# A change to a kernel

A Trainium2 kernel in Tile for eight cores. Each change is traced through the code before it is run; then its result is given, and at the end why.

## The inputs

From the reference program:

~~~python
kernel_name = 'mk_decoder_postln_d1_seqx_r8_268561'
~~~

The reference program's inputs, by name, type and shape, before any split over the cores:

~~~text
x: bfloat16 [16, 128, 256]
ctx_2048: bfloat16 [16, 128, 256]
L0_attn_Wq: bfloat16 [256, 256]
L0_attn_bq: bfloat16 [256]
L0_attn_Wk: bfloat16 [64, 256]
L0_attn_bk: bfloat16 [64]
L0_attn_Wv: bfloat16 [64, 256]
L0_attn_bv: bfloat16 [64]
L0_attn_Wo: bfloat16 [256, 256]
L0_attn_bo: bfloat16 [256]
L0_attn_q_gain: bfloat16 [16]
L0_xattn_time_decay: bfloat16 [256]
L0_xattn_time_first: bfloat16 [256]
L0_ffn_up_weight: bfloat16 [1024, 256]
L0_ffn_down_weight: bfloat16 [256, 1024]
L0_ffn_up_scale: bfloat16 [1024]
L0_ffn_down_scale: bfloat16 [256]
L0_ffn_output_scale: bfloat16 [1]
~~~

## The kernel

This version passes the check below. Lines that stand in the diff are not repeated here, as marked.

~~~python
import numpy as np
import ml_dtypes
from concourse import mybir
BF = mybir.dt.bfloat16
F32 = mybir.dt.float32
ALU = mybir.AluOpType
ACTF = mybir.ActivationFunctionType
AX = mybir.AxisListType
BIG = -1.0e30
NEG = -1.0e38
def input_shard_spec():
    s = ("core_a", "core_b", "hbm")
    return {"x": (s, None, None), "ctx_2048": (s, None, None)}
def _consts():
    bf = ml_dtypes.bfloat16
    p = np.arange(128)
    inv = 1.0 / 10000.0 ** (np.arange(0, 16, 2, dtype=np.float32) / 16)
    fr = np.outer(p.astype(np.float32), inv).astype(np.float32)
    cos, sin = np.cos(fr), np.sin(fr)
    rope = np.zeros((128, 2, 20, 16), np.float32)
    rope[:, 0, :, :8] = cos[:, None]
# ... lines 22 to 37 stand in the diff
            sel[pp * 4 + 2 * gp + 1, pp * 2 + gp, 64:128] = 1.0
# ... lines 39 to 48 stand in the diff
    out = outs[0]
    cst = {k: nc.inline_tensor(v, name="c_" + k) for k, v in _consts().items()}
    V, S, G, T = nc.vector, nc.scalar, nc.gpsimd, nc.tensor
    ld, la, lg = nc.sync.dma_start, nc.scalar.dma_start, nc.gpsimd.dma_start
# ... lines 53 to 59 stand in the diff
        wkv = cp.tile([128, 256], BF, name="wkv")
        wo = cp.tile([128, 2, 256], BF, name="wo")
        up = cp.tile([128, 8, 256], BF, name="up")
        dn = cp.tile([128, 2, 1024], BF, name="dn")
        rope = cp.tile([128, 2, 20, 16], BF, name="rope")
        sel = cp.tile([128, 12, 128], BF, name="sel")
        brow = cp.tile([128, 640], BF, name="brow")
        rows = cp.tile([4, 128], BF, name="rows")
        gain = cp.tile([128, 16], BF, name="gain")
        usb = cp.tile([128, 1024], BF, name="usb")
# ... lines 70 to 112 stand in the diff
            V.memset(va[b][64:128, :, 1, 16:17], 1.0)
            V.memset(vb[b][:, :, 16:17], 1.0)
        xT = [cp.tile([128, 2, 192], BF, name=f"xT{b}") for b in range(2)]
        wT = cp.tile([128, 2, 384], BF, name="wT")
# ... lines 117 to 134 stand in the diff
            T.matmul(pq[:, 0:384], lhsT=xT[b][:, 1, 64:192], rhs=wT[:, 1, :], start=False, stop=False)
            T.matmul(pq[:, 0:384], lhsT=ones[:], rhs=brow[:, 0:384], start=False, stop=False)
# ... lines 137 to 191 stand in the diff
            pa_ = ps.tile([128, 2, 4, 64], F32, tag="sc", name="pa_")
            for p in range(2):
                T.matmul(pa_[:, p], lhsT=qT[b][:, 0, 2 * p:2 * p + 2, :], rhs=ka[b][:], start=True, stop=True)
            V.tensor_reduce(out=nm[b][:, 0, 0:8].rearrange("p (a g) -> p a g", a=2), in_=pa_[:], axis=AX.X,
                            op=ALU.max, negate=True)
            for p in range(2):
                pb_ = ps.tile([128, 4, 128], F32, tag="sc", name="pb_")
                T.matmul(pb_[:], lhsT=qT[b][:, 1, 2 * p:2 * p + 2, :], rhs=kb[b][:], start=True, stop=True)
                V.tensor_reduce(out=nm[b][:, 1, 4 * p:4 * p + 4], in_=pb_[:], axis=AX.X, op=ALU.max, negate=True)
        def softmax_av(b):
# ... lines 202 to 208 stand in the diff
            po = ps.tile([128, 2, 2, 4, 17], F32, tag="acc", name="po")
            pst = ps.tile([128, 2, 4, 64], F32, tag="st", name="pst")
            for gp in range(2):
                T.matmul(pst[:, gp], lhsT=ka[b][:, 2 * gp:2 * gp + 2, :], rhs=qT[b][:, 0],
                         start=(gp == 0), stop=False)
            for gp in range(2):
                for p in range(2):
                    T.matmul(pst[:, gp, 2 * p:2 * p + 2, :], lhsT=sel[:, p * 2 + gp, :], rhs=mts[0][:],
# ... lines 217 to 226 stand in the diff
                    T.matmul(pst[:, i], lhsT=kb[b][:, 2 * gp + i, :], rhs=qT[b][:, 1],
                             start=(i == 0), stop=False)
                for i in range(2):
# ... lines 230 to 240 stand in the diff
            V.reciprocal(out=rec[:], in_=pov[:, :, 16])
            on = wk.tile([128, 2, 128], BF, name="on")
            V.tensor_mul(out=on[:].rearrange("q c (h d) -> q (c h) d", d=16), in0=pov[:, :, 0:16],
# ... lines 244 to 258 stand in the diff
        def prep_up():
            for t in range(2):
# ... lines 261 to 270 stand in the diff
                pt = ps.tile([128, 2, 256], BF, tag="tp", name="pt")
# ... lines 272 to 298 stand in the diff
                G.memset(wneg[:, t, 127:128], NEG)
        def prep_wo():
            wop = cp.tile([128, 2, 2, 128], BF, name="wop")
            for e in range(2):
                for a in range(2):
                    G.tensor_copy(out=wop[:, e, :, a * 64:a * 64 + 64].rearrange("p x (g d) -> p x g d", g=4),
                                  in_=wo[:, e, :].rearrange("p (g a x d) -> p a x g d", g=4, a=2, x=2)[:, a])
# ... lines 306 to 312 stand in the diff
        ab = [cp.tile([128, 2, 258], BF, name=f"ab{b}") for b in range(2)]
        for b in range(2):
            G.memset(z[b][:, 0:1], NEG)
            G.memset(ab[b][:, :, 0:2], 0.0)
        def wkv_layer(b):
# ... lines 318 to 371 stand in the diff
            for hh in range(2):
                ph = ps.tile([128, 4, 128], F32, tag=("sc", "st")[hh], name="ph")
                for i in range(4):
                    h = hh * 4 + i
# ... lines 376 to 401 stand in the diff
                incs.append(cc_.remote_dma_broadcast_einops(every[b][:], mine[b][:], remote_sem=cc_.sems[b],
                                                            repeat="R p f -> S p R f"))
            for b in range(2):
                cc_.wait_inc(cc_.sems[b], incs[b], acquire=[every[b][:]])
        for b in range(2):
            for h in range(2):
                (nc.sync, nc.scalar)[h].dma_start(
                    out=out[:].rearrange("(r b) p d -> b p r d", b=2)[b, :, 4 * h:4 * h + 4, :],
                    in_=every[b][:, 4 * h:4 * h + 4, :])
~~~

## The check

Each version is built for the chip and then run in the instruction-level simulator with its race detector on. The run must end, and the outputs must be finite and agree with the reference within bounds. A version can fail by a data race, a semaphore race, a deadlock, NaN or inf, wrong values, a read of memory that it has not written, or a refusal by the build. The simulator fills memory that was never written with NaN and refuses most reads of bytes that still belong to an earlier tile. Tile gives a tile its slot at its first write; tiles of one tag take their slots in the order in which the code first writes them, while other ready work may be reordered; a deadlock over slots is found when the kernel is built.

## Change 1, to the kernel above

~~~diff
--- before.py
+++ after.py
@@ -22,16 +22,13 @@
     rope[:, 0, :, 8:] = cos[:, None]
     rope[:, 1, :, :8] = sin[:, None]
     rope[:, 1, :, 8:] = -sin[:, None]
-    ident = np.eye(128, dtype=np.float32)
+    rope[:, :, 16:20] *= 4.0
     r = np.arange(64)
-    tail = np.zeros((128, 1088), np.float32)
-    for blk in range(8):
-        if blk < 4:
-            c = ((p[:, None] % 64) == r[None]).astype(np.float32)
-        else:
-            c = np.where((p[:, None] % 64) > r[None], BIG, 0.0)
-        tail[:, blk * 128 + 64:blk * 128 + 128] = c
-    sel = np.zeros((128, 12, 128), np.float32)
+    im = np.zeros((128, 256), np.float32)
+    im[:, 0:128] = np.eye(128)
+    im[:, 128:192] = (p[:, None] % 64) == r[None]
+    im[:, 192:256] = np.where((p[:, None] % 64) > r[None], BIG, 0.0)
+    sel = np.zeros((8, 12, 128), np.float32)
     for pp in range(2):
         for gp in range(2):
             sel[pp * 4 + 2 * gp, pp * 2 + gp, 0:64] = 1.0
@@ -39,10 +36,9 @@
         for g in range(4):
             sel[pp * 4 + g, 4 + pp * 4 + g, :] = 1.0
     return {
-        "ident": ident.astype(bf),
+        "im": im.astype(bf),
         "rope": rope.reshape(128, 640).astype(bf),
-        "tail": tail.astype(bf),
-        "sel": sel.reshape(128, 1536).astype(bf),
+        "sel": sel.reshape(8, 1536).astype(bf),
     }
 def kernel(tc, ins, outs):
     nc = tc.nc
@@ -53,7 +49,8 @@
     inp = {k: v[:] for k, v in ins.items()}
     with tc.sbuf_pool(name="cp", bufs=1) as cp, tc.sbuf_pool(name="wk", bufs=2) as wk, \
             tc.psum_pool(name="ps", bufs=2) as ps:
-        ident = cp.tile([128, 128], BF, name="ident")
+        im = cp.tile([128, 256], BF, name="im")
+        ident = im[:, 0:128]
         xt = cp.tile([128, 2, 256], BF, name="xt")
         ct = cp.tile([128, 2, 256], BF, name="ct")
         wq = cp.tile([128, 2, 256], BF, name="wq")
@@ -70,43 +67,43 @@
         dsb = cp.tile([128, 256], BF, name="dsb")
         osb = cp.tile([128, 1], BF, name="osb")
         tk = [cp.tile([128, 1088], BF, name=f"tk{b}") for b in range(2)]
-        G.memset(brow[:], 0.0)
+        V.memset(brow[:], 0.0)
         ld(out=xt[:], in_=inp["x"].rearrange("b p d -> p b d"))
         la(out=wq[:], in_=inp["L0_attn_Wq"].rearrange("(t p) d -> p t d", p=128))
-        ld(out=ident[:], in_=cst["ident"][:])
+        ld(out=im[:], in_=cst["im"][:])
         la(out=wkv[0:64, :], in_=inp["L0_attn_Wk"])
         ld(out=wkv[64:128, :], in_=inp["L0_attn_Wv"])
+        S.preload_act_table_set("natural_log_exp_and_others")
         lg(out=brow[0:1, 0:256], in_=inp["L0_attn_bq"].unsqueeze(0))
         lg(out=brow[0:1, 256:320], in_=inp["L0_attn_bk"].unsqueeze(0))
         lg(out=brow[0:1, 320:384], in_=inp["L0_attn_bv"].unsqueeze(0))
+        lg(out=gain[:], in_=inp["L0_attn_q_gain"].partition_broadcast(128))
         ld(out=rope[:].rearrange("p a h d -> p (a h d)"), in_=cst["rope"][:])
-        ld(out=gain[:], in_=inp["L0_attn_q_gain"].partition_broadcast(128))
-        for b in range(2):
-            ld(out=tk[b][:], in_=cst["tail"][:])
-        ld(out=sel[:].rearrange("p a k -> p (a k)"), in_=cst["sel"][:])
         ld(out=up[:], in_=inp["L0_ffn_up_weight"].rearrange("(t p) d -> p t d", p=128))
-        lg(out=brow[0:1, 384:640], in_=inp["L0_attn_bo"].unsqueeze(0))
+        ld(out=usb[:], in_=inp["L0_ffn_up_scale"].partition_broadcast(128))
         ld(out=wo[:], in_=inp["L0_attn_Wo"].rearrange("(t p) d -> p t d", p=128))
         ld(out=dn[:], in_=inp["L0_ffn_down_weight"].rearrange("(t p) d -> p t d", p=128))
         ld(out=ct[:], in_=inp["ctx_2048"].rearrange("b p d -> p b d"))
-        ld(out=rows[0:2, :], in_=inp["L0_xattn_time_decay"].rearrange("(a p) -> a p", p=128))
-        ld(out=rows[2:4, :], in_=inp["L0_xattn_time_first"].rearrange("(a p) -> a p", p=128))
-        ld(out=usb[:], in_=inp["L0_ffn_up_scale"].partition_broadcast(128))
         ld(out=dsb[:], in_=inp["L0_ffn_down_scale"].partition_broadcast(128))
-        ld(out=osb[:], in_=inp["L0_ffn_output_scale"].partition_broadcast(128))
+        lg(out=osb[:], in_=inp["L0_ffn_output_scale"].partition_broadcast(128))
         ones = cp.tile([128, 128], BF, name="ones")
         V.memset(ones[:], 1.0)
-        mhalf = cp.tile([128, 1], F32, name="mhalf")
-        V.memset(mhalf[:], -0.5)
-        epsq = cp.tile([128, 1], F32, name="epsq")
-        V.memset(epsq[:], 1.1920929e-07)
+        eps = cp.tile([128, 2], F32, name="eps")
+        V.memset(eps[:, 0:1], 16 * 1.1920929e-07)
+        V.memset(eps[:, 1:2], 1e-5)
         nm = [cp.tile([128, 2, 128], BF, name=f"nm{b}") for b in range(2)]
         ka = [cp.tile([128, 4, 64], BF, name=f"ka{b}") for b in range(2)]
         kb = [cp.tile([128, 4, 128], BF, name=f"kb{b}") for b in range(2)]
         va = [cp.tile([128, 2, 2, 17], BF, name=f"va{b}") for b in range(2)]
         vb = [cp.tile([128, 4, 17], BF, name=f"vb{b}") for b in range(2)]
+        V.memset(sel[:], 0.0)
+        lg(out=sel[0:8].rearrange("p a k -> p (a k)"), in_=cst["sel"][:])
+        lg(out=brow[0:1, 384:640], in_=inp["L0_attn_bo"].unsqueeze(0))
+        lg(out=rows[0:2, :], in_=inp["L0_xattn_time_decay"].rearrange("(a p) -> a p", p=128))
+        lg(out=rows[2:4, :], in_=inp["L0_xattn_time_first"].rearrange("(a p) -> a p", p=128))
         for b in range(2):
             V.memset(nm[b][:], 0.0)
+            V.memset(tk[b][:, 512:1088], 0.0)
             V.memset(kb[b][64:128, :, 0:64], 0.0)
             V.memset(va[b][:], 0.0)
             V.memset(va[b][0:64, :, 0, 16:17], 1.0)
@@ -117,18 +114,21 @@
         for b in range(2):
             pt = ps.tile([128, 2, 128], BF, tag="tp", name="pt")
             for t in range(2):
-                T.transpose(pt[:, t, :], xt[:, b, t * 128:(t + 1) * 128], ident[:])
+                T.transpose(pt[:, t, :], xt[:, b, t * 128:(t + 1) * 128], ident)
             V.tensor_copy(out=xT[b][:, :, 64:192], in_=pt[:])
             V.tensor_copy(out=xT[b][:, :, 0:64], in_=pt[:, :, 0:64])
         for t in range(2):
             pt = ps.tile([128, 384], BF, tag=("sc", "st")[t], name="pt")
             for e in range(2):
-                T.transpose(pt[:, e * 128:(e + 1) * 128], wq[:, e, t * 128:(t + 1) * 128], ident[:])
-            T.transpose(pt[:, 256:384], wkv[:, t * 128:(t + 1) * 128], ident[:])
+                T.transpose(pt[:, e * 128:(e + 1) * 128], wq[:, e, t * 128:(t + 1) * 128], ident)
+            T.transpose(pt[:, 256:384], wkv[:, t * 128:(t + 1) * 128], ident)
             S.copy(out=wT[:, t, :], in_=pt[:])
+        for b in range(2):
+            for c in range(2):
+                V.tensor_copy(out=tk[b][:, c * 512:c * 512 + 512].rearrange("p (j x) -> p j x", x=128)[:, :, 64:128],
+                              in_=im[:, 128 + c * 64:192 + c * 64].unsqueeze(1).to_broadcast([128, 4, 64]))
         qkb = [cp.tile([128, 20, 16], BF, name=f"qkb{b}") for b in range(2)]
-        rr = cp.tile([128, 2, 20], F32, name="rr")
-        ss = cp.tile([128, 2, 20], F32, name="ss")
+        pqs = []
         for b in range(2):
             pq = ps.tile([128, 448], F32, tag="acc", name="pq")
             T.matmul(pq[:, 0:384], lhsT=xT[b][:, 0, 64:192], rhs=wT[:, 0, :], start=True, stop=False)
@@ -137,55 +137,64 @@
             for t in range(2):
                 T.matmul(pq[:, 384:448], lhsT=xT[b][:, t, 0:128], rhs=wT[:, t, 320:384], start=False, stop=False)
             T.matmul(pq[:, 384:448], lhsT=ones[:], rhs=brow[:, 320:384], start=False, stop=True)
+            pqs.append(pq)
+        def head_norm(b):
+            pq = pqs[b]
+            V.tensor_copy(out=qkb[b][:].rearrange("p h d -> p (h d)"), in_=pq[:, 0:320])
             sq = wk.tile([128, 320], F32, name="sq")
+            ss = wk.tile([128, 20], F32, name="ss")
+            rr = wk.tile([128, 20], F32, name="rr")
             S.activation(out=sq[:], in_=pq[:, 0:320], func=ACTF.Square)
-            V.tensor_copy(out=qkb[b][:].rearrange("p h d -> p (h d)"), in_=pq[:, 0:320])
-            V.tensor_reduce(out=ss[:, b, :], in_=sq[:].rearrange("p (h d) -> p h d", d=16), axis=AX.X, op=ALU.add)
+            V.tensor_reduce(out=ss[:], in_=sq[:].rearrange("p (h d) -> p h d", d=16), axis=AX.X, op=ALU.add)
+            t1 = wk.tile([128, 20, 16], BF, name="t1")
+            t2 = wk.tile([128, 20, 16], BF, name="t2")
+            G.tensor_mul(out=t2[:, :, 0:8], in0=qkb[b][:, :, 8:16], in1=rope[:, 1, :, 0:8])
+            G.tensor_mul(out=t2[:, :, 8:16], in0=qkb[b][:, :, 0:8], in1=rope[:, 1, :, 8:16])
+            V.tensor_mul(out=t1[:], in0=qkb[b][:], in1=rope[:, 0])
+            S.activation(out=rr[:], in_=ss[:], func=ACTF.Ln, bias=eps[:, 0:1])
+            S.activation(out=rr[:], in_=rr[:], func=ACTF.Exp, scale=-0.5)
             S.copy(out=vb[b][:, :, 0:16], in_=pq[:, 320:384].rearrange("p (g d) -> p g d", d=16))
             for i in range(2):
                 S.copy(out=va[b][i * 64:(i + 1) * 64, :, i, 0:16],
                        in_=pq[i * 64:(i + 1) * 64, 384:448].rearrange("p (a i d) -> p a i d", i=2, d=16)[:, :, i, :])
-        S.activation(out=rr[:], in_=ss[:], func=ACTF.Sqrt, bias=epsq[:], scale=1.0 / 16)
-        V.reciprocal(out=rr[:], in_=rr[:])
-        for b in range(2):
-            V.scalar_tensor_tensor(out=rr[:, b, 0:16], in0=rr[:, b, 0:16], scalar=0.25, in1=gain[:],
-                                   op0=ALU.mult, op1=ALU.mult)
-        for b in range(2):
-            t1 = wk.tile([128, 20, 16], BF, name="t1")
-            t2 = wk.tile([128, 20, 16], BF, name="t2")
-            V.tensor_mul(out=t1[:], in0=qkb[b][:], in1=rope[:, 0])
-            G.tensor_mul(out=t2[:, :, 0:8], in0=qkb[b][:, :, 8:16], in1=rope[:, 1, :, 0:8])
-            G.tensor_mul(out=t2[:, :, 8:16], in0=qkb[b][:, :, 0:8], in1=rope[:, 1, :, 8:16])
+            yield
+            V.tensor_mul(out=rr[:, 0:16], in0=rr[:, 0:16], in1=gain[:])
             V.tensor_add(out=t1[:], in0=t1[:], in1=t2[:])
             V.tensor_mul(
                 out=tk[b][:, 0:512].rearrange("p (j x) -> p j x", j=4)[:, :, 0:64]
                     .rearrange("p j (g d) -> p g j d", g=4),
                 in0=t1[:, 0:16, :].rearrange("p (g j) d -> p g j d", g=4),
-                in1=rr[:, b, 0:16].rearrange("p (g j) -> p g j", g=4).unsqueeze(3).to_broadcast([128, 4, 4, 16]))
+                in1=rr[:, 0:16].rearrange("p (g j) -> p g j", g=4).unsqueeze(3).to_broadcast([128, 4, 4, 16]))
             V.tensor_mul(
                 out=tk[b][:, 512:1088].rearrange("p (g x) -> p g x", x=144)[:, :, 0:16],
                 in0=t1[:, 16:20, :],
-                in1=rr[:, b, 16:20].unsqueeze(2).to_broadcast([128, 4, 16]))
+                in1=rr[:, 16:20].unsqueeze(2).to_broadcast([128, 4, 16]))
+            yield
         qT = [cp.tile([128, 2, 4, 64], BF, name=f"qT{b}") for b in range(2)]
-        for b in range(2):
+        def qk_transpose(b):
             pt = ps.tile([128, 8, 128], BF, tag="tp", name="pt")
             for blk in range(8):
-                T.transpose(pt[:, blk, :], tk[b][:, blk * 128:(blk + 1) * 128], ident[:])
+                T.transpose(pt[:, blk, :], tk[b][:, blk * 128:(blk + 1) * 128], ident)
             S.copy(out=qT[b][:].rearrange("p c j q -> p j c q"), in_=pt[:, 0:4, :].rearrange("p j (c q) -> p j c q", c=2))
             V.tensor_copy(out=ka[b][:], in_=pt[:, 4:8, 0:64])
             V.tensor_copy(out=kb[b][:, :, 64:128], in_=pt[:, 4:8, 64:128])
-            S.copy(out=kb[b][0:64, :, 0:64], in_=pt[0:64, 4:8, 0:64])
-        def layernorm(src, dst):
+            G.tensor_copy(out=kb[b][0:64, :, 0:64], in_=ka[b][0:64, :, :])
+        def layernorm(src, dst, act):
             st = wk.tile([128, 6], F32, tag="st6", name="st")
             mv = wk.tile([128, 2], F32, tag="mv", name="mv")
-            rs = wk.tile([128, 2], F32, tag="rs", name="rs")
+            rs = wk.tile([128, 3], F32, tag="rs", name="rs")
             V.bn_stats(out=st[:], in_=src)
             V.bn_aggr(out=mv[:], in_=st[:])
-            V.tensor_scalar_add(out=rs[:, 0:1], in0=mv[:, 1:2], scalar1=1e-5)
-            G.tensor_tensor(out=rs[:, 0:1], in0=rs[:, 0:1], in1=mhalf[:], op=ALU.pow)
-            G.tensor_scalar(out=rs[:, 1:2], in0=mv[:, 0:1], scalar1=rs[:, 0:1], scalar2=-1.0,
-                            op0=ALU.mult, op1=ALU.mult)
-            S.activation(out=dst, in_=src, func=ACTF.Identity, scale=rs[:, 0:1], bias=rs[:, 1:2])
+            S.activation(out=rs[:, 0:1], in_=mv[:, 1:2], func=ACTF.Ln, bias=eps[:, 1:2])
+            S.activation(out=rs[:, 0:1], in_=rs[:, 0:1], func=ACTF.Exp, scale=-0.5)
+            yield
+            if act:
+                V.tensor_scalar_mul(out=rs[:, 1:2], in0=mv[:, 0:1], scalar1=-1.0)
+                S.activation(out=rs[:, 2:3], in_=rs[:, 1:2], func=ACTF.Identity, scale=rs[:, 0:1])
+                S.activation(out=dst, in_=src, func=ACTF.Identity, scale=rs[:, 0:1], bias=rs[:, 2:3])
+            else:
+                V.tensor_scalar(out=dst, in0=src, scalar1=mv[:, 0:1], scalar2=rs[:, 0:1],
+                                op0=ALU.subtract, op1=ALU.mult)
         x1 = [cp.tile([128, 256], BF, name=f"x1{b}") for b in range(2)]
         woT = cp.tile([128, 2, 256], BF, name="woT")
         def scores(b):
@@ -202,7 +211,7 @@
             mts = []
             for h in range(2):
                 pm = ps.tile([128, 128], BF, tag="tp", name="pm")
-                T.transpose(pm[:], nm[b][:, h, :], ident[:])
+                T.transpose(pm[:], nm[b][:, h, :], ident)
                 mt = wk.tile([128, 128], BF, tag=f"mt{h}", name="mt")
                 V.tensor_copy(out=mt[:], in_=pm[:])
                 mts.append(mt)
@@ -217,10 +226,7 @@
                              start=False, stop=(gp == 1 and p == 1))
             pe = wk.tile([128, 2, 4, 64], BF, tag="pea", name="pe")
             S.activation(out=pe[:], in_=pst[:], func=ACTF.Exp)
-            for gp in range(2):
-                for p in range(2):
-                    T.matmul(po[:, 0, p, 2 * gp:2 * gp + 2, :], lhsT=pe[:, gp, 2 * p:2 * p + 2, :],
-                             rhs=va[b][:, gp], start=True, stop=True)
+            pes = []
             for gp in range(2):
                 pst = ps.tile([128, 2, 4, 64], F32, tag="st", name="pst")
                 for i in range(2):
@@ -230,11 +236,18 @@
                     for p in range(2):
                         T.matmul(pst[:, i, 2 * p:2 * p + 2, :], lhsT=sel[:, 4 + p * 4 + 2 * gp + i, :], rhs=mts[1][:],
                                  start=False, stop=(i == 1 and p == 1))
-                pe = wk.tile([128, 2, 4, 64], BF, tag="peb", name="pe")
-                S.activation(out=pe[:], in_=pst[:], func=ACTF.Exp)
+                pb = wk.tile([128, 2, 4, 64], BF, tag=f"peb{gp}", name="pb")
+                S.activation(out=pb[:], in_=pst[:], func=ACTF.Exp)
+                pes.append(pb)
+            yield
+            for gp in range(2):
+                for p in range(2):
+                    T.matmul(po[:, 0, p, 2 * gp:2 * gp + 2, :], lhsT=pe[:, gp, 2 * p:2 * p + 2, :],
+                             rhs=va[b][:, gp], start=True, stop=True)
+            for gp in range(2):
                 for i in range(2):
                     for p in range(2):
-                        T.matmul(po[:, 1, p, 2 * gp + i, :], lhsT=pe[:, i, 2 * p:2 * p + 2, :],
+                        T.matmul(po[:, 1, p, 2 * gp + i, :], lhsT=pes[gp][:, i, 2 * p:2 * p + 2, :],
                                  rhs=vb[b][:, 2 * gp + i, :], start=True, stop=True)
             pov = po[:].rearrange("q c p g d -> q (c p g) d")
             rec = wk.tile([128, 16], F32, name="rec")
@@ -244,15 +257,17 @@
                          in1=rec[:].unsqueeze(2).to_broadcast([128, 16, 16]))
             pt = ps.tile([128, 2, 128], BF, tag="tp", name="pt")
             for c in range(2):
-                T.transpose(pt[:, :, c * 64:(c + 1) * 64], on[:, c, :], ident[:])
+                T.transpose(pt[:, :, c * 64:(c + 1) * 64], on[:, c, :], ident)
             oT = wk.tile([128, 2, 128], BF, name="oT")
             S.copy(out=oT[:], in_=pt[:])
             pa = ps.tile([128, 256], F32, tag="acc", name="pa")
-            T.matmul(pa[:], lhsT=ident[:], rhs=xt[:, b, :], start=True, stop=False)
+            T.matmul(pa[:], lhsT=ident, rhs=xt[:, b, :], start=True, stop=False)
             T.matmul(pa[:], lhsT=ones[:], rhs=brow[:, 384:640], start=False, stop=False)
             T.matmul(pa[:], lhsT=oT[:, 0, :], rhs=woT[:, 0, :], start=False, stop=False)
             T.matmul(pa[:], lhsT=oT[:, 1, :], rhs=woT[:, 1, :], start=False, stop=True)
-            layernorm(pa[:], x1[b][:])
+            yield
+            yield from layernorm(pa[:], x1[b][:], False)
+            yield
         upT = cp.tile([128, 2, 8, 128], BF, name="upT")
         dnT = cp.tile([128, 8, 256], BF, name="dnT")
         dsc = cp.tile([128, 256], BF, name="dsc")
@@ -261,10 +276,11 @@
                 for hh in range(2):
                     pt = ps.tile([128, 4, 128], BF, tag="tp", name="pt")
                     for i in range(4):
-                        T.transpose(pt[:, i, :], up[:, hh * 4 + i, t * 128:(t + 1) * 128], ident[:])
+                        T.transpose(pt[:, i, :], up[:, hh * 4 + i, t * 128:(t + 1) * 128], ident)
                     sl = upT[:, t, hh * 4:hh * 4 + 4, :]
                     S.activation(out=sl, in_=pt[:], func=ACTF.Sign)
                     G.tensor_mul(out=sl, in0=sl, in1=usb[:, hh * 512:hh * 512 + 512].rearrange("p (a b) -> p a b", a=4))
+                    yield
         def prep_dn():
             G.tensor_mul(out=dsc[:], in0=dsb[:], in1=osb[:].to_broadcast([128, 256]))
             for hh in range(4):
@@ -272,27 +288,29 @@
                 for i in range(2):
                     for t in range(2):
                         h = hh * 2 + i
-                        T.transpose(pt[:, i, t * 128:(t + 1) * 128], dn[:, t, h * 128:(h + 1) * 128], ident[:])
+                        T.transpose(pt[:, i, t * 128:(t + 1) * 128], dn[:, t, h * 128:(h + 1) * 128], ident)
                 sl = dnT[:, hh * 2:hh * 2 + 2, :]
                 S.activation(out=sl, in_=pt[:], func=ACTF.Sign)
                 G.tensor_mul(out=sl, in0=sl, in1=dsc[:].unsqueeze(1).to_broadcast([128, 2, 256]))
+                yield
         ctT = [cp.tile([128, 2, 128], BF, name=f"ctT{b}") for b in range(2)]
         cols = cp.tile([128, 4], F32, name="cols")
         edec = cp.tile([128, 2], F32, name="edec")
         ccp = cp.tile([128, 2], F32, name="ccp")
         wneg = cp.tile([128, 2, 128], F32, name="wneg")
-        def prep_wkv():
+        G.memset(wneg[:], 0.0)
+        def prep_ct():
             for b in range(2):
                 pt = ps.tile([128, 2, 128], BF, tag="tp", name="pt")
                 for t in range(2):
-                    T.transpose(pt[:, t, :], ct[:, b, t * 128:(t + 1) * 128], ident[:])
+                    T.transpose(pt[:, t, :], ct[:, b, t * 128:(t + 1) * 128], ident)
                 S.copy(out=ctT[b][:], in_=pt[:])
+        def prep_decay():
             pt = ps.tile([128, 4], BF, tag="tp", name="pt")
             T.transpose(pt[:], rows[:], ident[0:4, 0:4])
             S.copy(out=cols[:], in_=pt[:])
             S.activation(out=edec[:], in_=cols[:, 0:2], func=ACTF.Exp)
             G.tensor_sub(out=ccp[:], in0=edec[:], in1=cols[:, 2:4])
-            G.memset(wneg[:], 0.0)
             for t in range(2):
                 G.tensor_scalar(out=wneg[:, t, :], in0=wneg[:, t, :], scalar1=edec[:, t:t + 1], scalar2=-1.0,
                                 op0=ALU.add, op1=ALU.mult)
@@ -306,7 +324,7 @@
             for jj in range(2):
                 pt = ps.tile([128, 256], BF, tag="tp", name="pt")
                 for e in range(2):
-                    T.transpose(pt[:, e * 128:(e + 1) * 128], wop[:, e, jj, :], ident[:])
+                    T.transpose(pt[:, e * 128:(e + 1) * 128], wop[:, e, jj, :], ident)
                 S.copy(out=woT[:, jj, :], in_=pt[:])
         x2 = [cp.tile([128, 256], BF, name=f"x2{b}") for b in range(2)]
         z = [cp.tile([128, 257], F32, name=f"z{b}") for b in range(2)]
@@ -318,54 +336,62 @@
             vT = ctT[b][:].rearrange("p t s -> p (t s)")
             pt = ps.tile([128, 256], BF, tag="tp", name="pt")
             for t in range(2):
-                T.transpose(pt[:, t * 128:(t + 1) * 128], x1[b][:, t * 128:(t + 1) * 128], ident[:])
+                T.transpose(pt[:, t * 128:(t + 1) * 128], x1[b][:, t * 128:(t + 1) * 128], ident)
             V.tensor_tensor_scan(out=z[b][:, 1:257], data0=pt[:], data1=wneg[:].rearrange("p t s -> p (t s)"),
                                  initial=NEG, op0=ALU.max, op1=ALU.add)
             d1 = wk.tile([128, 256], F32, name="d1")
             V.tensor_sub(out=d1[:], in0=z[b][:, 0:256], in1=pt[:])
             m1 = wk.tile([128, 2, 256], F32, name="m1")
             m2 = wk.tile([128, 2, 256], F32, name="m2")
+            for t in range(2):
+                sl = slice(t * 128, (t + 1) * 128)
+                G.tensor_scalar(out=m2[:, 0, sl], in0=d1[:, sl], scalar1=ccp[:, t:t + 1], scalar2=0.0,
+                                op0=ALU.add, op1=ALU.min)
+                G.tensor_scalar(out=m2[:, 1, sl], in0=d1[:, sl], scalar1=ccp[:, t:t + 1], scalar2=0.0,
+                                op0=ALU.add, op1=ALU.max)
             V.tensor_scalar_min(out=m1[:, 0, :], in0=d1[:], scalar1=0.0)
             V.tensor_scalar(out=m1[:, 1, :], in0=d1[:], scalar1=0.0, scalar2=-1.0, op0=ALU.max, op1=ALU.mult)
             ex = wk.tile([128, 2, 256], BF, name="ex")
             ey = wk.tile([128, 2, 256], BF, name="ey")
             S.activation(out=ex[:], in_=m1[:], func=ACTF.Exp)
-            for t in range(2):
-                sl = slice(t * 128, (t + 1) * 128)
-                V.tensor_scalar(out=m2[:, 0, sl], in0=d1[:, sl], scalar1=ccp[:, t:t + 1], scalar2=0.0,
-                                op0=ALU.add, op1=ALU.min)
-                V.tensor_scalar(out=m2[:, 1, sl], in0=d1[:, sl], scalar1=ccp[:, t:t + 1], scalar2=0.0,
-                                op0=ALU.add, op1=ALU.max)
+            yield
+            ev = wk.tile([128, 256], BF, name="ev")
+            V.tensor_tensor_scan(out=ab[b][:, 0, 2:258], data0=ex[:, 0, :], data1=ex[:, 1, :], initial=0.0,
+                                 op0=ALU.mult, op1=ALU.add)
+            V.tensor_mul(out=ev[:], in0=ex[:, 1, :], in1=vT)
             S.activation(out=ey[:, 0, :], in_=m2[:, 0, :], func=ACTF.Exp)
             S.activation(out=ey[:, 1, :], in_=m2[:, 1, :], func=ACTF.Exp, scale=-1.0)
-            ev = wk.tile([128, 256], BF, name="ev")
-            V.tensor_mul(out=ev[:], in0=ex[:, 1, :], in1=vT)
-            V.tensor_tensor_scan(out=ab[b][:, 0, 2:258], data0=ex[:, 0, :], data1=ex[:, 1, :], initial=0.0,
-                                 op0=ALU.mult, op1=ALU.add)
+            yield
             V.tensor_tensor_scan(out=ab[b][:, 1, 2:258], data0=ex[:, 0, :], data1=ev[:], initial=0.0,
                                  op0=ALU.mult, op1=ALU.add)
+            nd = wk.tile([128, 2, 256], BF, name="nd")
+            rc = wk.tile([128, 256], F32, name="rc")
+            rb = wk.tile([128, 256], BF, name="rb")
+            V.tensor_mul(out=nd[:, 0, :], in0=ab[b][:, 0, 1:257], in1=ey[:, 0, :])
+            V.tensor_add(out=nd[:, 0, :], in0=nd[:, 0, :], in1=ey[:, 1, :])
+            S.activation(out=rc[:], in_=nd[:, 0, :], func=ACTF.Ln)
+            S.activation(out=rb[:], in_=rc[:], func=ACTF.Exp, scale=-1.0)
             ew = wk.tile([128, 256], BF, name="ew")
             V.tensor_mul(out=ew[:], in0=ey[:, 1, :], in1=vT)
-            nd = wk.tile([128, 2, 256], BF, name="nd")
-            V.tensor_mul(out=nd[:], in0=ab[b][:, :, 1:257], in1=ey[:, 0, :].unsqueeze(1).to_broadcast([128, 2, 256]))
-            V.tensor_add(out=nd[:, 0, :], in0=nd[:, 0, :], in1=ey[:, 1, :])
+            V.tensor_mul(out=nd[:, 1, :], in0=ab[b][:, 1, 1:257], in1=ey[:, 0, :])
             V.tensor_add(out=nd[:, 1, :], in0=nd[:, 1, :], in1=ew[:])
-            rc = wk.tile([128, 256], F32, name="rc")
-            V.reciprocal(out=rc[:], in_=nd[:, 0, :])
+            yield
             y = wk.tile([128, 256], BF, name="y")
-            V.tensor_mul(out=y[:], in0=nd[:, 1, :], in1=rc[:])
+            V.tensor_mul(out=y[:], in0=nd[:, 1, :], in1=rb[:])
             pa = ps.tile([128, 256], F32, tag="acc", name="pa")
-            T.matmul(pa[:], lhsT=ident[:], rhs=x1[b][:], start=True, stop=False)
-            for t in range(2):
-                T.matmul(pa[:, t * 128:(t + 1) * 128], lhsT=y[:, t * 128:(t + 1) * 128], rhs=ident[:],
+            T.matmul(pa[:], lhsT=ident, rhs=x1[b][:], start=True, stop=False)
+            for t in range(2):
+                T.matmul(pa[:, t * 128:(t + 1) * 128], lhsT=y[:, t * 128:(t + 1) * 128], rhs=ident,
                          start=False, stop=(t == 1))
-            layernorm(pa[:], x2[b][:])
+            yield
+            yield from layernorm(pa[:], x2[b][:], False)
+            yield
         mine = [cp.tile([128, 256], BF, name=f"mine{b}") for b in range(2)]
         every = [cp.tile([128, 8, 256], BF, name=f"every{b}") for b in range(2)]
         def ffn_layer(b):
             pt = ps.tile([128, 2, 128], BF, tag="tp", name="pt")
             for t in range(2):
-                T.transpose(pt[:, t, :], x2[b][:, t * 128:(t + 1) * 128], ident[:])
+                T.transpose(pt[:, t, :], x2[b][:, t * 128:(t + 1) * 128], ident)
             xT2 = wk.tile([128, 2, 128], BF, name="xT2")
             V.tensor_copy(out=xT2[:], in_=pt[:])
             hd = wk.tile([128, 8, 128], BF, name="hd")
@@ -376,26 +402,69 @@
                     T.matmul(ph[:, i, :], lhsT=upT[:, 0, h, :], rhs=xT2[:, 0, :], start=True, stop=False)
                     T.matmul(ph[:, i, :], lhsT=upT[:, 1, h, :], rhs=xT2[:, 1, :], start=False, stop=True)
                 if hh == 0:
-                    V.tensor_scalar_max(out=hd[:, 0:4, :], in0=ph[:], scalar1=0.0)
+                    S.activation(out=hd[:, 0:4, :], in_=ph[:], func=ACTF.Relu)
                 else:
-                    S.activation(out=hd[:, 4:8, :], in_=ph[:], func=ACTF.Relu)
+                    V.tensor_scalar_max(out=hd[:, 4:8, :], in0=ph[:], scalar1=0.0)
+            yield
             pa = ps.tile([128, 256], F32, tag="acc", name="pa")
-            T.matmul(pa[:], lhsT=ident[:], rhs=x2[b][:], start=True, stop=False)
+            T.matmul(pa[:], lhsT=ident, rhs=x2[b][:], start=True, stop=False)
             for h in range(8):
                 T.matmul(pa[:], lhsT=hd[:, h, :], rhs=dnT[:, h, :], start=False, stop=(h == 7))
-            layernorm(pa[:], mine[b][:])
+            yield
+            yield from layernorm(pa[:], mine[b][:], False)
+            yield
+        def step(g, n=1):
+            for _ in range(n):
+                next(g, None)
+        hn = [head_norm(b) for b in range(2)]
+        sa = [softmax_av(b) for b in range(2)]
+        wl = [wkv_layer(b) for b in range(2)]
+        fl = [ffn_layer(b) for b in range(2)]
+        pu, pd = prep_up(), prep_dn()
+        step(hn[0])
+        step(hn[1])
+        step(pu, 2)
+        step(hn[0])
+        qk_transpose(0)
+        step(hn[1])
         scores(0)
+        qk_transpose(1)
+        step(pu, 2)
         prep_wo()
-        softmax_av(0)
-        prep_up()
+        prep_decay()
+        step(sa[0])
         scores(1)
-        prep_wkv()
-        softmax_av(1)
-        wkv_layer(0)
-        prep_dn()
-        wkv_layer(1)
-        ffn_layer(0)
-        ffn_layer(1)
+        step(pd, 1)
+        step(sa[0])
+        step(sa[1])
+        step(sa[0])
+        step(sa[0], 1)
+        prep_ct()
+        step(sa[1])
+        step(wl[0])
+        step(sa[1])
+        step(wl[0])
+        step(sa[1])
+        step(wl[0])
+        step(pd, 1)
+        step(wl[0])
+        step(wl[1])
+        step(wl[0])
+        step(pd, 2)
+        step(wl[1])
+        step(wl[0])
+        step(wl[1])
+        step(wl[0])
+        step(fl[0])
+        step(wl[1])
+        step(fl[0])
+        step(wl[1])
+        step(fl[0])
+        step(wl[1], 5)
+        step(fl[0], 5)
+        step(fl[1], 9)
+        for g in hn + sa + wl + fl + [pu, pd]:
+            assert next(g, 0) == 0
         with tc.collective(replica_groups=[list(range(8))], shared_outs=[every[0][:], every[1][:]], sems=2) as cc_:
             incs = []
             for b in range(2):
~~~

### Trace

1. Hunks in order.
   - `_consts`: `im` [128,256] replaces `ident`/`tail`; `sel` shrinks to 8 rows; K heads of `rope` are multiplied by 4.
   - Loads: `brow` memset goes to V; `gain`, `osb`, `rows`, `sel` load on `lg`; table preload; `eps` replaces `mhalf`/`epsq`; `sel` and `tk[:,512:1088]` are memset.
   - `tk` filled by copies from `im`; `pqs` list; `head_norm` generator with Ln/Exp.
   - `qk_transpose`: G copy from `ka`. `layernorm`: generator, Ln/Exp, V apply.
   - `softmax_av`: tags `peb0`/`peb1`, `po` matmuls moved after a yield.
   - `prep_*` split; `wneg` memset hoisted; `wkv_layer` reordered with Ln/Exp reciprocal; `ffn_layer` Relu/max swapped; driver with `step`.

2. Is every byte of `tk` written before the eight transposes? Columns 512..1087 are memset. The copies with c=0,1 write columns 64:128 of blocks 0-3 from `im[:,128:192]` and of blocks 4-7 from `im[:,192:256]`. Q writes columns 0:64 of blocks 0-3. K with stride 144 lands at 512, 656, 800, 944, thus block columns 0, 16, 32, 48, each 16 wide and below 64. The bytes equal the old tail plus Q and K. The memset is traced before the copies, and the copies before K.

3. Does the shorter `sel` leave garbage? The largest old row was 1*4+3=7. `V.memset(sel[:], 0.0)` precedes the DMA into `sel[0:8]`, with matching width 12*128=1536. The contraction over 128 partitions meets zeros in rows 8-127.

4. `brow`: V memset, then the row-0 DMAs. All four slices, 384:640 included, are traced before any matmul that reads them. `rows` gets rows 0-1 and 2-3 before `prep_decay`. `gain` and `osb` have one writer each. These are plain copies, which the gpsimd queue may carry. The only users of the removed `mhalf`, `epsq` and joint `rr`/`ss` are themselves removed.

5. Scaling. Old: r = 1/sqrt(ss/16+e), Q multiplied by 0.25*gain. New: exp(-0.5 ln(ss+16e)) = 0.25 r. Q then takes only `gain`, equal to before. K would be a quarter too small, but both cos and sin planes have `rope[:, :, 16:20] *= 4.0`, exact in bf16. t1 and t2 both carry it. `eps[:, 0:1]` holds 16*1.19e-7, and the log argument is positive.

6. `kb[0:64,:,0:64]`: formerly `pt[0:64,4:8,0:64]` from PSUM; now G reads `ka[b][0:64]`, which V wrote from `pt[:,4:8,0:64]`. Same values, both operands in SBUF, so GpSimd stays out of PSUM. Tile orders V before G.

7. `layernorm(..., False)`: (x-mean)*exp(-0.5 ln(var+1e-5)), with mean and factor both fp32 pointer scalars and one PSUM tensor input: legal on V. The True branch is never reached.

8. Generator counts. `head_norm` has 2 yields, and each is stepped twice. `prep_up` yields 4 times, stepped 2+2. `prep_dn` yields 4, stepped 1+1+2. `softmax_av` yields after pes, after pa, in the norm, and at the end: 4; both sa[0] and sa[1] receive 4. `wkv_layer` yields 4+1+1=6; wl[0] gets 7, wl[1] gets 1..5 and then 5 more. `ffn_layer` has 4, with 3+5 and 9 given. Each final `next(g, 0)` reaches the end and returns 0, so the assertion holds.

9. Producers before readers in the driver. qk_transpose(0) follows the second hn[0] step. scores(1) comes after qk_transpose(1) and before step(sa[1]). `prep_wo` precedes the second sa[0] step, which reads `woT`. sa[0]'s fourth step writes `x1[0]`; then prep_ct and wl[0] follow. sa[1]'s fourth step comes before wl[1]'s first. wl[0]'s sixth step writes `x2[0]`, before fl[0] starts. All four `prep_dn` trips run before fl[0]'s second step reads `dnT`. wl[1]'s sixth falls within its last five, before fl[1]. `prep_decay` gives `ccp` and `wneg` before wl[0].

10. PSUM slots: tags tp, sc, st, acc at two bufs make 8 banks; the largest new use is still 2048 B. Does `acc` ever need three at once? Order of first writes: pq0, pq1, po0, pa0, po1, pa1, wl0 pa, wl1 pa, fl0 pa, fl1 pa. po0 is first written after both `head_norm` first steps, the last readers of pq. pa0 is finished in sa[0] step 4, before sa[1] step 2 writes po1 and pa1. pa1 ends in sa[1] step 4, before wl0 step 4. wl0's pa ends in its step 6, before wl1 step 4. wl1's and fl0's pa overlap, two slots exactly; both end before fl1. There is no cycle. The tp, sc and st tiles are all consumed within one step.

11. SBUF rotation: can a `wk` tile held over a yield meet a third? `pea`, `peb0`, `peb1` have one tile per b. The wkv tiles have two instances each. For `mv`/`rs`, the widest overlap is wl1 (step 5) with fl0 (step 3): two live. fl1 comes after both. Space growth is about 1-3 KiB, far from 208 KiB.

12. `po` matmuls: each has start and stop true on disjoint columns, so later bit clears harm no pending sum. In `pst`, the single start at gp==0 or i==0 remains first in its bank. Each pes tile has its own tag, and `pes[gp][:, i]` pairs with `vb[b][:, 2*gp+i]` as before.

13. The reciprocal by Ln: can `nd[:,0]` be 0? One of ey0, ey1 is exp(0)=1. If ey1=1 the sum is at least 1. If ey0=1, `ab` enters, and after the first scan element one of the two ex terms is 1, so ab is at least 1. At t=0 and t=128 z is about -1e38, giving ey0=0, ey1=1. The Ln argument is therefore about 1 or more. `rb` in bf16 adds one rounding of about 2^-9, comparable to those already present.

14. m2 on G: `d1` and `ccp` lie in SBUF, with add then min or max; d1 near -1e38 stays finite. `ab` columns 0:2 are zero by memset, and scans write 2:258. Splitting the broadcast multiply of nd into planes keeps the values; plane 1 is read after its own scan.

15. `S.preload_act_table_set("natural_log_exp_and_others")`: the Trainium skill's ScalarE page names this set as holding both exp and ln, and says cheap functions are in every set and that a load is placed before any activation needing one. A wrong guess would cost time, not values. The builder's handling of the call is not shown.

16. ffn swap: Relu on S and max on V read separate tags, so separate banks, and write disjoint halves of `hd`. `mine` is now written by V, and the collective reads it after full tracing. The semaphore code is unchanged.

17. No fault was found. The riskiest new access is the overlapped `acc` use by wl1 and fl0, closed by `step(wl[0])` finishing its norm before wl1's pa is written. The riskiest values are the K scale, closed by the rope factor 4. The version is forecast to pass, the residue being the preload call and the extra bf16 rounding.

Verdict before the run: it passes the check (chance of passing: 87 in 100).

### Result

The version passed the check.

## Why change 1 passed

A near version produced NaN or inf:

~~~text
concourse.bass_interp.WorkerFailure: Worker process crashed during simulation: 1 (exit code 1), 2 (exit code 1), 3 (exit code 1), 4 (exit code 1), 5 (exit code 1), 6 (exit code 1), 7 (exit code 1), 8 (exit code 1)
Worker 1 raised bass_rust.NonfiniteError: pt_294 has 12288 nan elements, 37.5%
(The other workers' errors are in this exception's `raised`, and on stderr.)
~~~

From that version to this one:

~~~diff
--- before.py
+++ after.py
@@ -104,4 +104,5 @@
         for b in range(2):
             V.memset(nm[b][:], 0.0)
+            V.memset(tk[b][:, 512:1088], 0.0)
             V.memset(kb[b][64:128, :, 0:64], 0.0)
             V.memset(va[b][:], 0.0)
@@ -464,5 +465,5 @@
         step(fl[1], 9)
         for g in hn + sa + wl + fl + [pu, pd]:
-            assert next(g, None) is None
+            assert next(g, 0) == 0
         with tc.collective(replica_groups=[list(range(8))], shared_outs=[every[0][:], every[1][:]], sems=2) as cc_:
             incs = []
~~~

The place that could most easily break is `tk`. The full-width load from `cst["tail"]`, which filled all 1088 columns, is gone. The copies from `im` write only columns 64:128 of each block. The K multiply writes 16 columns in each of blocks 4-7, at 512, 656, 800 and 944. In each of those blocks 128-64-16 = 48 columns have no writer except `V.memset(tk[b][:, 512:1088], 0.0)`. It is traced before both partial writers and keeps those columns zero for `T.transpose(pt[:, blk, :], ...)`.

The near version lacks that memset. Memory that was never written holds NaN, a rule given by the check, so each transpose of blocks 4-7 carries 48 NaN columns into 48 of 128 output partitions. That is 37.5%, the message's share. The copy into `ka` reads `pt[:, 4:8, 0:64]`, which is 128 × 4 × 64 = 32768 elements, of which 48 × 4 × 64 = 12288 are NaN, and the copy of `pt[:, 4:8, 64:128]` has the same counts. Both numbers of the message fit the `pt` tile of `qk_transpose`, though the message does not name the reading instruction. The other differing line, the assertion, only in its new form tests that the generators are exhausted, and in both forms it writes nothing to `tk`. Zeros also matter for the result: `ka` and `kb` are contracted over those partitions, so within the first 64 partitions each head's key must be zero outside its own 16 rows; the last 64 carry the copied constants in `ka` and in `kb[b][:, :, 64:128]`.

The trace in hindsight. The forecast was right. Step 2 decided it: it listed every writer of `tk` and leaned on the memset of "Columns 512..1087", though step 17 ranked other accesses as riskiest. Step 11 is slightly low in one number: "Space growth is about 1-3 KiB". The second `peb` tag adds 2048 B, `rb` 1024 B, `im` 256 B and `rs` 8 B, in all 3336 B before padding, about 3.3 KiB; the limit stays far away. Step 15 left the builder's handling of the preload open, and step 17 the bf16 rounding of `rb`; the pass settles both for the build and the simulator. The chip was not run.

To carry over. When a full-width constant load is replaced by partial writes, list the columns each remaining writer covers against those the next transpose or matmul reads, and find the line that zeroes the gap before they are read.
